# A change to a kernel

A Trainium2 kernel in Tile for eight cores. Each change is traced through the code before it is run; then its result is given, and at the end why.

## The inputs

From the reference program:

~~~python
kernel_name = 'mk_prb_d1_jaxref_r8_58ccf2'
~~~

The reference program's inputs, by name, type and shape, before any split over the cores:

~~~text
L0_attn_x: bfloat16 [2, 1024, 256]
L0_attn_W_q: bfloat16 [256, 256]
L0_attn_W_k: bfloat16 [256, 64]
L0_attn_W_v: bfloat16 [256, 64]
L0_attn_W_o: bfloat16 [256, 256]
L0_ffn_Wr: bfloat16 [256, 8]
L0_ffn_Wg: bfloat16 [8, 256, 256]
L0_ffn_Wu: bfloat16 [8, 256, 256]
L0_ffn_Wd: bfloat16 [8, 256, 256]
~~~

## The kernel

This version passes the check below.

~~~python
import math
import ml_dtypes
import numpy as np
import concourse.bass as bass
from concourse import mybir
BF = mybir.dt.bfloat16
F32 = mybir.dt.float32
ACT = mybir.ActivationFunctionType
ALU = mybir.AluOpType
AX = mybir.AxisListType
S = 1024
D = 256
NH = 16
NKV = 4
HD = 16
NE = 8
LIMIT = 7.0
EPS = 1e-5
def input_shard_spec():
    return {"L0_attn_x": ("core_a", None, None)}
def rope_tables():
    pos = np.arange(S, dtype=np.float64)
    half = HD // 2
    freq = 1.0 / 10000.0 ** (np.arange(half) / half)
    ang = pos[None, :] * freq[:, None]
    c = np.repeat(np.cos(ang), 2, axis=0)
    s = np.repeat(np.sin(ang), 2, axis=0)
    csk = np.tile(np.concatenate([c, s], 0), (4, 1))
    cos = np.tile(c, (8, 1))
    sin = np.tile(s, (8, 1))
    csk2 = np.concatenate([csk, csk], 1).astype(ml_dtypes.bfloat16)
    cs = np.stack([cos, sin], 1).astype(ml_dtypes.bfloat16)
    return csk2, cs
def kernel(tc, ins, outs):
    nc = tc.nc
    x_d = ins["L0_attn_x"]
    out_d = outs[0]
    csk_np, cs_np = rope_tables()
    csk_d = nc.inline_tensor(csk_np, name="rope_k")
    cs_d = nc.inline_tensor(cs_np, name="rope_q")
    id_d = nc.inline_tensor(np.eye(128).astype(ml_dtypes.bfloat16), name="ident128")
    from contextlib import ExitStack
    with ExitStack() as st:
        const = st.enter_context(tc.sbuf_pool(name="const", bufs=1))
        work = st.enter_context(tc.sbuf_pool(name="work", bufs=4))
        epool = st.enter_context(tc.sbuf_pool(name="epool", bufs=14))
        ps = st.enter_context(tc.psum_pool(name="ps", bufs=1))
        count = [0]
        def bank(b, shape, dt=F32):
            count[0] += 1
            return ps.tile(shape, dt, offset=2048 * b, name="ps%d" % count[0])
        x_sb = const.tile([128, 8, D], BF, name="x_sb")
        cs = const.tile([128, 2, 256], BF, name="cs")
        csk = const.tile([128, S], BF, name="csk")
        pid = nc.sync.partition_id()
        off = nc.sync.snap((pid % 4) * 256)
        def load_x(b, o):
            nc.sync.dma_start(out=x_sb[:, 2 * b:2 * b + 2, :], in_=x_d[0, bass.ds(o, 256), :].rearrange("(t p) d -> p t d", p=128))
        load_x(0, off)
        offs = [off] + [nc.sync.snap(((pid + b) % 4) * 256) for b in range(1, 4)]
        for b in range(1, 4):
            load_x(b, offs[b])
        nc.sync.dma_start(out=cs[:], in_=cs_d[:, :, bass.ds(off, 256)])
        nc.sync.dma_start(out=csk[:], in_=csk_d[:, bass.ds(off, S)])
        wq = const.tile([128, 2, D], BF, name="wq")
        wk = const.tile([128, 2, 64], BF, name="wk")
        wv = const.tile([128, 2, 64], BF, name="wv")
        wr = const.tile([128, 2, NE], BF, name="wr")
        wo = const.tile([128, 2, D], BF, name="wo")
        ident = const.tile([128, 128], BF, name="ident")
        kp = "(k p) n -> p k n"
        eps_t = const.tile([128, 1], F32, name="eps_t")
        junk = const.tile([128, 1], F32, name="junk")
        nc.vector.memset(eps_t[:], EPS)
        nc.scalar.activation(junk[:], eps_t[:], ACT.Exp)
        nc.scalar.dma_start(out=wq[:], in_=ins["L0_attn_W_q"].rearrange(kp, p=128))
        nc.scalar.dma_start(out=ident[:], in_=id_d[:, :])
        nc.scalar.dma_start(out=wk[:], in_=ins["L0_attn_W_k"].rearrange(kp, p=128))
        nc.sync.dma_start(out=wv[:], in_=ins["L0_attn_W_v"].rearrange(kp, p=128))
        nc.sync.dma_start(out=wr[:], in_=ins["L0_ffn_Wr"].rearrange(kp, p=128))
        wg = const.tile([128, NE, 2, D], BF, name="wg")
        wu = const.tile([128, NE, 2, D], BF, name="wu")
        wd = const.tile([128, NE, 2, D], BF, name="wd")
        ek = "e (k p) n -> p e k n"
        for e0 in range(0, NE, 2):
            for w, nm in ((wg, "L0_ffn_Wg"), (wu, "L0_ffn_Wu"), (wd, "L0_ffn_Wd")):
                nc.sync.dma_start(out=w[:, e0:e0 + 2], in_=ins[nm][e0:e0 + 2].rearrange(ek, p=128))
        nc.sync.dma_start(out=wo[:], in_=ins["L0_attn_W_o"].rearrange(kp, p=128))
        mhalf = const.tile([128, 1], F32, name="mhalf")
        ones = const.tile([128, 512], BF, name="ones")
        vaug = const.tile([128, 8, NKV, HD + 1], BF, name="vaug")
        wqa = const.tile([128, 2, NH, 2, HD], BF, name="wqa")
        wqb = const.tile([128, 2, NH, 2, HD], BF, name="wqb")
        wkx = const.tile([128, 2, NKV, 2, HD], BF, name="wkx")
        stats = const.tile([128, 8, 6], F32, name="stats")
        mv = const.tile([128, 8, 2], F32, name="mv")
        rstd = const.tile([128, 8], F32, name="rstd")
        kscale = const.tile([128, 2], F32, name="kscale")
        nmr = const.tile([128, 2], F32, name="nmr")
        xn = const.tile([128, 2, D], BF, name="xn")
        xnT = const.tile([128, 2, 256], BF, name="xnT")
        xT = const.tile([128, 2, S], BF, name="xT")
        csr = const.tile([128, 2, 256], BF, name="csr")
        wqc = const.tile([128, 2, D], BF, name="wqc")
        xs = const.tile([128, 6, D], BF, name="xs")
        wvc = const.tile([128, 2, 64], BF, name="wvc")
        kk = const.tile([128, S], BF, name="kk")
        qq = const.tile([128, 4, 256], BF, name="qq")
        lg = const.tile([128, 2, NE], F32, name="lg")
        wgt = const.tile([128, 2, NE], BF, name="wgt")
        wbc = const.tile([128, NE, 256], BF, name="wbc")
        act_t = const.tile([128, 2, NE, 2, 128], BF, name="act_t")
        fin = const.tile([128, 2, D], BF, name="fin")
        attn = const.tile([128, 2, NH, HD], BF, name="attn")
        every = const.tile([128, 2, 8, D], BF, name="every")
        avg = const.tile([128, 128], BF, name="avg")
        ones_f = const.tile([128, 128], F32, name="ones_f")
        def prep_consts():
            nc.gpsimd.memset(ones[:], 1.0)
            nc.gpsimd.memset(mhalf[:], -0.5)
            nc.gpsimd.memset(avg[:], 1.0 / D)
            nc.gpsimd.memset(ones_f[:], 1.0)
            nc.gpsimd.memset(vaug[:, :, :, HD:HD + 1], 1.0)
        def center_weights(b):
            cm = bank(b, [128, 384])
            for w, c0, n in ((wq, 0, D), (wk, D, 64), (wv, D + 64, 64)):
                for k in range(2):
                    nc.tensor.matmul(cm[:, c0:c0 + n], avg[:], w[:, k, :], start=(k == 0), stop=(k == 1))
            def center_q():
                nc.vector.tensor_tensor(wqc[:], wq[:], cm[:, 0:D].unsqueeze(1).to_broadcast([128, 2, D]), ALU.subtract)
            def center_k():
                out = wkx[:].rearrange("p k h u (i two) -> p k h u i two", two=2)
                w_p = wk[:].rearrange("p k (h i two) -> p k h i two", two=2, i=8)
                m_p = cm[:, D:D + 64].rearrange("p (h i two) -> p h i two", two=2, i=8)
                for k in range(2):
                    nc.vector.tensor_tensor(wkx[:, k, :, 0, :], wk[:, k].rearrange("p (h d) -> p h d", d=HD), cm[:, D:D + 64].rearrange("p (h d) -> p h d", d=HD), ALU.subtract)
                    nc.vector.tensor_tensor(out[:, k, :, 1, :, 0], m_p[:, :, :, 1], w_p[:, k, :, :, 1], ALU.subtract)
                    nc.vector.tensor_tensor(out[:, k, :, 1, :, 1], w_p[:, k, :, :, 0], m_p[:, :, :, 0], ALU.subtract)
            def center_v():
                nc.vector.tensor_tensor(wvc[:], wv[:], cm[:, D + 64:D + 128].unsqueeze(1).to_broadcast([128, 2, 64]), ALU.subtract)
            return center_q, center_k, center_v
        wqb_v = wqb[:].rearrange("p k h u (i two) -> p (k h) u i two", two=2)
        wq_p = wqc[:].rearrange("p k (h i two) -> p (k h) i two", two=2, i=8)
        def wqa_copy():
            wqa_v = wqa[:].rearrange("p k h u d -> p (k h) u d")
            wq_h = wqc[:].rearrange("p k (h d) -> p (k h) d", d=HD).unsqueeze(2).to_broadcast([128, 2 * NH, 2, HD])
            nc.vector.tensor_copy(out=wqa_v, in_=wq_h)
        def wqb_odd(eng, u):
            f = eng.copy if eng is nc.scalar else eng.tensor_copy
            f(out=wqb_v[:, :, u, :, 1], in_=wq_p[:, :, :, 0])
        def wqb_even(eng, u):
            eng.tensor_scalar(out=wqb_v[:, :, u, :, 0], in0=wq_p[:, :, :, 1], scalar1=-1.0, scalar2=None, op0=ALU.mult)
        def ln_stats(t):
            nc.vector.bn_stats(out=stats[:, t, :], in_=x_sb[:, t, :])
        def ln_aggr(t):
            nc.vector.bn_aggr(out=mv[:, t, :], in_=stats[:, t, :])
        def ln_rstd(t0, t1):
            nc.gpsimd.tensor_tensor(rstd[:, t0:t1], mv[:, t0:t1, 1], eps_t[:].to_broadcast([128, t1 - t0]), ALU.add)
            nc.gpsimd.tensor_tensor(rstd[:, t0:t1], rstd[:, t0:t1], mhalf[:].to_broadcast([128, t1 - t0]), ALU.pow)
        def key_scale(t):
            nc.gpsimd.tensor_scalar(out=kscale[:, t:t + 1], in0=rstd[:, t:t + 1], scalar1=0.25, scalar2=None, op0=ALU.mult)
        def scale_x(eng, t):
            eng.tensor_scalar(out=xs[:, t - 2, :], in0=x_sb[:, t, :], scalar1=rstd[:, t:t + 1], scalar2=None, op0=ALU.mult)
        def own_norm(eng):
            nc.vector.scalar_tensor_tensor(nmr[:], mv[:, 0:2, 0], -1.0, rstd[:, 0:2], ALU.mult, ALU.mult)
            for t in range(2):
                eng.tensor_scalar(out=xn[:, t, :], in0=x_sb[:, t, :], scalar1=rstd[:, t:t + 1], scalar2=nmr[:, t:t + 1], op0=ALU.mult, op1=ALU.add)
        def query_tables(b, t):
            dg = work.tile([128, 128], F32, tag="dg", name="dg")
            nc.vector.tensor_scalar(out=dg[:], in0=ident[:], scalar1=rstd[:, t:t + 1], scalar2=None, op0=ALU.mult)
            bc = bank(b, [128, 128])
            nc.tensor.matmul(bc[:], ones_f[:], dg[:], start=True, stop=True)
            nc.vector.tensor_tensor(csr[:, :, t * 128:(t + 1) * 128], cs[:, :, t * 128:(t + 1) * 128], bc[:].unsqueeze(1).to_broadcast([128, 2, 128]), ALU.mult)
        def transposes(b, dst, src, tiles, eng):
            n = len(tiles)
            pt = bank(b, [128, 2, n, 128], BF)
            for j, t in enumerate(tiles):
                for k in range(2):
                    nc.tensor.transpose(pt[:, k, j, :], src[:, t, k * 128:(k + 1) * 128], ident[:])
            view = pt[:].rearrange("p k t c -> p k (t c)")
            if eng is nc.scalar:
                eng.copy(out=dst, in_=view)
            else:
                eng.tensor_copy(out=dst, in_=view)
        def kproj(b, c0, n):
            pk = bank(b, [128, n])
            for k in range(2):
                nc.tensor.matmul(pk[:], wkx[:, k].rearrange("p h u d -> p (h u d)"), xT[:, k, c0:c0 + n], start=(k == 0), stop=(k == 1))
            return lambda: nc.vector.tensor_tensor(kk[:, c0:c0 + n], pk[:], csk[:, c0:c0 + n], ALU.mult)
        def vproj(b, t0, n):
            pv = bank(b, [128, n, 64])
            for t in range(n):
                for k in range(2):
                    nc.tensor.matmul(pv[:, t, :], xT[:, k, (t0 + t) * 128:(t0 + t + 1) * 128], wvc[:, k, :], start=(k == 0), stop=(k == 1))
            view = pv[:].rearrange("p t (g d) -> p t g d", d=HD)
            if t0 >= 2:
                return lambda: nc.vector.tensor_copy(out=vaug[:, t0:t0 + n, :, 0:HD], in_=view)
            rs = rstd[:, t0:t0 + n].unsqueeze(2).unsqueeze(3).to_broadcast([128, n, NKV, HD])
            return lambda: nc.vector.tensor_tensor(vaug[:, t0:t0 + n, :, 0:HD], view, rs, ALU.mult)
        def qproj(b, h, second):
            pq = bank(b, [128, 4, 128])
            src = wqb if second else wqa
            for rep in range(4):
                for k in range(2):
                    lhsT = src[:, k, rep * 4:rep * 4 + 4].rearrange("p h u d -> p (h u d)")
                    nc.tensor.matmul(pq[:, rep, :], lhsT, xT[:, k, h * 128:(h + 1) * 128], start=(k == 0), stop=(k == 1))
            q = work.tile([128, 4, 128], BF, tag="q%d" % second, bufs=2, name="q%d" % second)
            tab = csr[:, 1 if second else 0, h * 128:(h + 1) * 128].unsqueeze(1).to_broadcast([128, 4, 128])
            return q, lambda: nc.vector.tensor_tensor(q[:], pq[:], tab, ALU.mult)
        def qadd(h, qa, qb):
            nc.vector.tensor_tensor(qq[:, :, h * 128:(h + 1) * 128], qa[:], qb[:], ALU.add)
        def router_logits(b):
            prt = bank(b, [128, 3, NE])
            for t in range(2):
                for k in range(2):
                    nc.tensor.matmul(prt[:, t, :], xT[:, k, t * 128:(t + 1) * 128], wr[:, k, :], start=(k == 0), stop=(k == 1))
            for k in range(2):
                nc.tensor.matmul(prt[:, 2, :], ones[:, 0:128], wr[:, k, :], start=(k == 0), stop=(k == 1))
            rt = const.tile([128, 3, NE], F32, name="rt")
            mx = const.tile([128, 2, 8], F32, name="mx")
            negm = const.tile([128, 2], F32, name="negm")
            nm1 = const.tile([128, 2], F32, name="nm1")
            nc.vector.tensor_copy(out=rt[:], in_=prt[:])
            nc.vector.tensor_scalar(out=negm[:], in0=mv[:, 0:2, 0], scalar1=-1.0, scalar2=None, op0=ALU.mult)
            for t in range(2):
                nc.vector.scalar_tensor_tensor(lg[:, t, :], rt[:, 2, :], negm[:, t:t + 1], rt[:, t, :], ALU.mult, ALU.add)
            nc.vector.tensor_tensor(lg[:], lg[:], rstd[:, 0:2].unsqueeze(2).to_broadcast([128, 2, NE]), ALU.mult)
            for t in range(2):
                nc.vector.max(out=mx[:, t, :], in_=lg[:, t, :])
            nc.vector.tensor_scalar(out=nm1[:], in0=mx[:, :, 0], scalar1=-1.0, scalar2=None, op0=ALU.mult)
            return mx, nm1
        def router_exp(nm1):
            ex = const.tile([128, 2, NE], F32, name="ex")
            for t in range(2):
                nc.scalar.activation(ex[:, t, :], lg[:, t, :], ACT.Exp, bias=nm1[:, t:t + 1], scale=1.0)
            return ex
        def router_weights(mx, ex):
            msk = const.tile([128, 2, NE], F32, name="msk")
            den2 = const.tile([128, 2], F32, name="den2")
            for t in range(2):
                nc.vector.scalar_tensor_tensor(msk[:, t, :], lg[:, t, :], mx[:, t, 1:2], ex[:, t, :], ALU.is_ge, ALU.mult)
            nc.vector.tensor_reduce(out=den2[:], in_=msk[:], axis=AX.X, op=ALU.add)
            nc.vector.reciprocal(den2[:], den2[:])
            nc.vector.tensor_tensor(wgt[:], msk[:], den2[:].unsqueeze(2).to_broadcast([128, 2, NE]), ALU.mult)
        w_dram = st.enter_context(tc.tile_pool(name="dram", bufs=1, space=bass.MemoryType.DRAM)).tile([NE, 256], BF, name="w_dram")
        def w_broadcast(b):
            pw = bank(b, [NE, 256])
            for t in range(2):
                nc.tensor.matmul(pw[:, t * 128:(t + 1) * 128], wgt[:, t, :], ident[:], start=True, stop=True)
            wT = const.tile([NE, 256], BF, name="wT")
            nc.vector.tensor_scalar(out=wT[:], in0=pw[:], scalar1=0.5, scalar2=None, op0=ALU.mult)
            nc.sync.dma_start(out=w_dram[:, :], in_=wT[:])
            nc.sync.dma_start(out=wbc[:], in_=w_dram[:, :].unsqueeze(0).to_broadcast([128, NE, 256]))
        def ffn_mm(p, b=7):
            h, e = divmod(p, NE)
            gu = bank(b, [128, 2, 2, 128])
            for m, w in enumerate((wg, wu)):
                for c in range(2):
                    for k in range(2):
                        nc.tensor.matmul(gu[:, m, c, :], w[:, e, k, c * 128:(c + 1) * 128], xnT[:, k, h * 128:(h + 1) * 128], start=(k == 0), stop=(k == 1))
            return gu
        def ffn_evac(p, gu):
            g = work.tile([128, 2, 2, 128], BF, tag="gu", name="gu_sb")
            nc.vector.tensor_copy(out=g[:], in_=gu[:])
            return g
        def ffn_tanh(g):
            t = work.tile([128, 2, 128], F32, tag="t", name="t")
            nc.scalar.activation(t[:], g[:, 0], ACT.Tanh, scale=0.5)
            return t
        def ffn_uw(p, g, eng):
            h, e = divmod(p, NE)
            uw = work.tile([128, 2, 128], BF, tag="uw", name="uw")
            wb = wbc[:, e, h * 128:(h + 1) * 128].unsqueeze(1).to_broadcast([128, 2, 128])
            eng.tensor_tensor(uw[:], g[:, 1], wb, ALU.mult)
            return uw
        def ffn_gate(g, t):
            a = work.tile([128, 2, 128], BF, tag="a", name="a")
            nc.vector.scalar_tensor_tensor(a[:], t[:], 1.0, g[:, 0], ALU.add, ALU.mult)
            nc.vector.tensor_scalar(out=a[:], in0=a[:], scalar1=2 * LIMIT, scalar2=-2 * LIMIT, op0=ALU.min, op1=ALU.max)
            return a
        def ffn_act(p, a, uw, eng):
            h, e = divmod(p, NE)
            eng.tensor_tensor(act_t[:, h, e], a[:], uw[:], ALU.mult)
        DS = D - HD
        def down(p, o):
            h, e = divmod(p, NE)
            for c in range(2):
                nc.tensor.matmul(o, act_t[:, h, e, c, :], wd[:, e, c, 0:DS], start=False, stop=True, skip_group_check=True)
        def scores(s):
            h, kt = divmod(s, 8)
            bufs = [bank(2 * ((2 * s + j) % 3), [128, 2, 512]) for j in range(2)]
            for g in range(4):
                p0 = 32 * g
                nc.tensor.matmul(bufs[g // 2][:, g % 2, :], kk[p0:p0 + 32, kt * 128:(kt + 1) * 128], qq[p0:p0 + 32, :, h * 128:(h + 1) * 128], start=True, stop=True)
            return bufs
        def expo(sc, kt):
            e = epool.tile([128, 2, 4, 128], BF, tag="e", name="e")
            nc.scalar.activation(e[:].rearrange("p g r q -> p (g r q)"), sc[:].rearrange("p g q -> p (g q)"), ACT.Exp, scale=kscale[:, kt:kt + 1] if kt < 2 else 0.25)
            return e
        def av_step(step, e, av):
            kt, pair = divmod(step % 16, 2)
            for gi in range(2):
                g = 2 * pair + gi
                for rep in range(4):
                    hd = rep * 4 + g
                    nc.tensor.matmul(av[:, hd * (HD + 1):(hd + 1) * (HD + 1)], e[:, gi, rep, :], vaug[:, kt, g, :], start=(step % 16 == 0 and gi == 0 and rep == 0), stop=True, skip_group_check=True)
        NA = NH * (HD + 1)
        def attn_norm(h, av):
            view = av[:, 0:NA].rearrange("p (n d) -> p n d", d=HD + 1)
            rec = work.tile([128, NH], F32, tag="rec", name="rec")
            nc.vector.reciprocal(rec[:], view[:, :, HD])
            nc.vector.tensor_tensor(attn[:, h], view[:, :, 0:HD], rec[:].unsqueeze(2).to_broadcast([128, NH, HD]), ALU.mult)
        def attn_out(h, av, b1, b2):
            o = av[:, NA:512]
            def tail_columns():
                o2 = bank(b2, [128, HD])
                for e in range(NE):
                    for c in range(2):
                        nc.tensor.matmul(o2[:], act_t[:, h, e, c, :], wd[:, e, c, DS:D], start=(e == 0 and c == 0), stop=False)
                return o2
            o2 = tail_columns() if b1 != b2 else None
            pt = bank(b1, [128, 2, 128], BF)
            flat = attn[:, h].rearrange("p n d -> p (n d)")
            for k in range(2):
                nc.tensor.transpose(pt[:, k, :], flat[:, k * 128:(k + 1) * 128], ident[:])
            aT = work.tile([128, 2, 128], BF, tag="aT", name="aT")
            nc.vector.tensor_copy(out=aT[:], in_=pt[:])
            for k in range(2):
                nc.tensor.matmul(o, aT[:, k, :], wo[:, k, 0:DS], start=False, stop=True, skip_group_check=True)
            o2 = o2 or tail_columns()
            for k in range(2):
                nc.tensor.matmul(o2[:], aT[:, k, :], wo[:, k, DS:D], start=False, stop=(k == 1))
            nc.vector.tensor_tensor(fin[:, h, 0:DS], o, x_sb[:, h, 0:DS], ALU.add)
            nc.vector.tensor_tensor(fin[:, h, DS:D], o2[:], x_sb[:, h, DS:D], ALU.add)
        def exchange(h):
            with tc.collective(replica_groups=[list(range(8))], shared_outs=[every[:, h]], sems=1) as cc:
                (recv,) = cc.sems
                cc.remote_dma_broadcast_einops(every[:, h], fin[:, h], remote_sem=recv, repeat="R p f -> S p R f")
                cc.wait_inc(recv, 16, acquire=[every[:, h]])
            nc.sync.dma_start(out=out_d.rearrange("b (r t p) d -> t p (b r) d", p=128, t=2)[h], in_=every[:, h])
        E = mybir.EngineType
        with tc.manual_schedule(engines={E.PE, E.Activation, E.DVE, E.Pool}):
            prep_consts()
            warm = bank(0, [128, 512])
            for _ in range(5):
                nc.tensor.matmul(warm[:], ones[:, 0:128], ones[:], start=True, stop=True)
            center_q, center_k, center_v = center_weights(1)
            center_q()
            ln_stats(0)
            ln_aggr(0)
            ln_rstd(0, 1)
            key_scale(0)
            transposes(4, xT[:, :, 0:256], x_sb, [0, 1], nc.scalar)
            wqa_copy()
            wqb_even(nc.vector, 0)
            wqb_even(nc.vector, 1)
            wqb_odd(nc.scalar, 0)
            wqb_odd(nc.scalar, 1)
            qa, qam = qproj(6, 0, 0)
            qb, qbm = qproj(7, 0, 1)
            query_tables(3, 0)
            center_k()
            k0 = kproj(5, 0, 256)
            qam()
            qbm()
            k0()
            qadd(0, qa, qb)
            es = {}
            sc = scores(0)
            for t in range(1, 4):
                ln_stats(t)
            for t in range(1, 4):
                ln_aggr(t)
            ln_rstd(1, 4)
            key_scale(1)
            center_v()
            es[0] = expo(sc[0], 0)
            vm = vproj(6, 0, 2)
            nsc = scores(1)
            es[1] = expo(sc[1], 0)
            sc = nsc
            for t in range(2, 4):
                scale_x(nc.vector, t)
            vm()
            transposes(7, xT[:, :, 256:512], xs, [0, 1], nc.vector)
            for t in range(4, 8):
                ln_stats(t)
            km = kproj(6, 256, 256)
            es[2] = expo(sc[0], 1)
            km()
            nsc = scores(2)
            es[3] = expo(sc[1], 1)
            sc = nsc
            for t in range(4, 8):
                ln_aggr(t)
            ln_rstd(4, 8)
            for t in range(4, 8):
                scale_x(nc.vector if t > 5 else nc.gpsimd, t)
            es[4] = expo(sc[0], 2)
            nsc = scores(3)
            es[5] = expo(sc[1], 2)
            sc = nsc
            transposes(7, xT[:, :, 512:1024], xs, [2, 3, 4, 5], nc.vector)
            km2 = kproj(6, 512, 512)
            km2()
            own_norm(nc.gpsimd)
            vm = vproj(7, 2, 6)
            vm()
            transposes(6, xnT[:], xn, [0, 1], nc.vector)
            nsc = None
            ffn = {2: [0], 3: [1], 4: [2, 3], 5: [4], 6: [5, 6], 7: [7]}
            for w in range(8, 16):
                ffn[w] = [w]
            evacs, tanhs, posts, downs = [], [], [], []
            av = None
            todo = list(range(6))
            done_av = False
            def mm(ps_):
                for i, p in enumerate(ps_):
                    if i:
                        evac_all()
                    evacs.append((p, ffn_mm(p)))
            def evac_all():
                for p, gu in evacs:
                    g = ffn_evac(p, gu)
                    tanhs.append((p, g))
                evacs.clear()
            def tanh_all(eng):
                for p, g in tanhs:
                    t = ffn_tanh(g)
                    posts.append((p, g, t))
                tanhs.clear()
            def post_all(eng):
                for p, g, t in posts:
                    uw = ffn_uw(p, g, eng)
                    a = ffn_gate(g, t)
                    ffn_act(p, a, uw, eng)
                    downs.append(p)
                posts.clear()
            mm(ffn[2])
            for w in range(3, 16):
                es[2 * w] = expo(sc[0], w % 8)
                if w == 3:
                    av = bank(6, [128, 512])
                elif w == 9:
                    attn_norm(0, av)
                elif w == 10:
                    av = bank(6, [128, 512])
                eng = nc.vector if w in (10, 11, 12, 15) else nc.gpsimd
                evac_all()
                ready = list(downs)
                if w != 3:
                    post_all(eng)
                n = 3 if w < 15 else 4
                lim = 16 if w < 10 else 32
                for s_ in [s for s in todo[:n] if s < lim]:
                    av_step(s_, es[s_], av)
                    todo.remove(s_)
                if w < 15:
                    nsc = scores(w + 1)
                es[2 * w + 1] = expo(sc[1], w % 8)
                sc = nsc
                todo += [2 * w, 2 * w + 1]
                tanh_all(eng)
                if w == 3:
                    mx, nm1 = router_logits(7)
                    ex = router_exp(nm1)
                    router_weights(mx, ex)
                    w_broadcast(7)
                if w in (5, 6):
                    second = w - 5
                    if not second:
                        query_tables(7, 1)
                    qx = qproj(7, 1, second)
                    qx[1]()
                    if second:
                        qadd(1, qa, qx[0])
                    qa = qx[0]
                if w == 9:
                    ready = list(downs)
                for p in ready:
                    if (p < 8) == (w < 10):
                        down(p, av[:, NA:512])
                        downs.remove(p)
                if w == 9:
                    attn_out(0, av, 7, 7)
                    exchange(0)
                mm(ffn[w] if w < 15 else [])
                if w == 14:
                    mm([])
            gu = ffn_mm(15, 0)
            for s_ in todo:
                av_step(s_, es[s_], av)
            g = ffn_evac(15, gu)
            t = ffn_tanh(g)
            posts.append((15, g, t))
            attn_norm(1, av)
            post_all(nc.vector)
            for p in downs:
                down(p, av[:, NA:512])
            attn_out(1, av, 4, 2)
            exchange(1)
~~~

## The check

Each version is built for the chip and then run in the instruction-level simulator with its race detector on. The run must end, and the outputs must be finite and agree with the reference within bounds. A version can fail by a data race, a semaphore race, a deadlock, NaN or inf, wrong values, a read of memory that it has not written, or a refusal by the build. The simulator fills memory that was never written with NaN and refuses most reads of bytes that still belong to an earlier tile. Tile gives a tile its slot at its first write; tiles of one tag take their slots in the order in which the code first writes them, while other ready work may be reordered; a deadlock over slots is found when the kernel is built.

## Change 1, to the kernel above

~~~diff
--- before.py
+++ after.py
@@ -76,7 +76,7 @@
         nc.scalar.dma_start(out=wq[:], in_=ins["L0_attn_W_q"].rearrange(kp, p=128))
         nc.scalar.dma_start(out=ident[:], in_=id_d[:, :])
         nc.scalar.dma_start(out=wk[:], in_=ins["L0_attn_W_k"].rearrange(kp, p=128))
-        nc.sync.dma_start(out=wv[:], in_=ins["L0_attn_W_v"].rearrange(kp, p=128))
+        nc.scalar.dma_start(out=wv[:], in_=ins["L0_attn_W_v"].rearrange(kp, p=128))
         nc.sync.dma_start(out=wr[:], in_=ins["L0_ffn_Wr"].rearrange(kp, p=128))
         wg = const.tile([128, NE, 2, D], BF, name="wg")
         wu = const.tile([128, NE, 2, D], BF, name="wu")
@@ -123,12 +123,14 @@
             nc.gpsimd.memset(vaug[:, :, :, HD:HD + 1], 1.0)
         def center_weights(b):
             cm = bank(b, [128, 384])
-            for w, c0, n in ((wq, 0, D), (wk, D, 64), (wv, D + 64, 64)):
+            def means(w, c0, n):
                 for k in range(2):
                     nc.tensor.matmul(cm[:, c0:c0 + n], avg[:], w[:, k, :], start=(k == 0), stop=(k == 1))
             def center_q():
+                means(wq, 0, D)
                 nc.vector.tensor_tensor(wqc[:], wq[:], cm[:, 0:D].unsqueeze(1).to_broadcast([128, 2, D]), ALU.subtract)
             def center_k():
+                means(wk, D, 64)
                 out = wkx[:].rearrange("p k h u (i two) -> p k h u i two", two=2)
                 w_p = wk[:].rearrange("p k (h i two) -> p k h i two", two=2, i=8)
                 m_p = cm[:, D:D + 64].rearrange("p (h i two) -> p h i two", two=2, i=8)
@@ -137,6 +139,7 @@
                     nc.vector.tensor_tensor(out[:, k, :, 1, :, 0], m_p[:, :, :, 1], w_p[:, k, :, :, 1], ALU.subtract)
                     nc.vector.tensor_tensor(out[:, k, :, 1, :, 1], w_p[:, k, :, :, 0], m_p[:, :, :, 0], ALU.subtract)
             def center_v():
+                means(wv, D + 64, 64)
                 nc.vector.tensor_tensor(wvc[:], wv[:], cm[:, D + 64:D + 128].unsqueeze(1).to_broadcast([128, 2, 64]), ALU.subtract)
             return center_q, center_k, center_v
         wqb_v = wqb[:].rearrange("p k h u (i two) -> p (k h) u i two", two=2)
@@ -346,21 +349,22 @@
                 nc.tensor.matmul(warm[:], ones[:, 0:128], ones[:], start=True, stop=True)
             center_q, center_k, center_v = center_weights(1)
             center_q()
+            transposes(4, xT[:, :, 0:256], x_sb, [0, 1], nc.scalar)
             ln_stats(0)
             ln_aggr(0)
             ln_rstd(0, 1)
             key_scale(0)
-            transposes(4, xT[:, :, 0:256], x_sb, [0, 1], nc.scalar)
             wqa_copy()
+            center_k()
+            k0 = kproj(5, 0, 256)
             wqb_even(nc.vector, 0)
             wqb_even(nc.vector, 1)
+            center_v()
             wqb_odd(nc.scalar, 0)
             wqb_odd(nc.scalar, 1)
             qa, qam = qproj(6, 0, 0)
+            query_tables(3, 0)
             qb, qbm = qproj(7, 0, 1)
-            query_tables(3, 0)
-            center_k()
-            k0 = kproj(5, 0, 256)
             qam()
             qbm()
             k0()
@@ -373,7 +377,6 @@
                 ln_aggr(t)
             ln_rstd(1, 4)
             key_scale(1)
-            center_v()
             es[0] = expo(sc[0], 0)
             vm = vproj(6, 0, 2)
             nsc = scores(1)
~~~

### Trace

1. The diff, in order.
 - The `wv` load moves from `nc.sync` to `nc.scalar`; same tile and shape.
 - `center_weights`: the six averaging matmuls into `cm` (bank 1, 1536 bytes) become `means(w, c0, n)`, called inside `center_q`, `center_k`, `center_v`.
 - Schedule: `transposes(4, ...)` (bank 4) goes ahead of `ln_stats(0)`; `center_k()` and `kproj(5, 0, 256)` (bank 5) go after `wqa_copy()`; `center_v()` goes after the two `wqb_even` calls; `query_tables(3, 0)` (bank 3) goes ahead of `qproj(7, 0, 1)`.
 - The late `center_v()` after `key_scale(1)` is removed.

2. The `wv` load. Can ACT issue it, and does the reader still wait? The Trainium skill's DMA page lists plain copies from SP and ACT as HWDGE, both on the same 16 engines. The source is `[128, 2, 64]` bf16 without cast or transpose. The first reader is `means(wv, D + 64, 64)` on PE, then the subtract on DVE; both depend on tile `wv`, whose writer is now another queue, and Tile generates that wait. The load is written before the manual block and depends on nothing, so ACT likely issues it ahead of the xT copy. No problem here.

3. Names and coverage of `means`. `cm`, `avg` and the weights are in scope. The calls are `(wq, 0, 256)`, `(wk, 256, 64)`, `(wv, 320, 64)`: columns 0-255, 256-319, 320-383, the same as the removed loop. Each subtract reads only its own columns: `cm[:, 0:D]`, `cm[:, D:D + 64]`, `cm[:, D + 64:D + 128]`. Each is written by the call just above it. `avg` comes from `prep_consts()`, first in the block. No column is read unwritten.

4. Accumulation in bank 1. Does `start=(k == 0)` for `wk` destroy the `wq` means? The PSUM page of the Trainium skill says `first_mm` clears bits over the bank but not data. For wq, k=0 overwrites and k=1 adds, closing the group before wk k=0 starts; wv follows the same way. No other PE write to bank 1 falls between k=0 and k=1 of any group. The sums are intact.

5. PE now writes bank 1 while DVE has just read it. Could `means(wk)` collide with the `center_q` subtract? Columns differ but the bank is shared, and the skill makes that an error if simultaneous. Both accesses are to tile `cm`, and Tile serializes any same-bank pair of two engines within a tensor. So `means(wk)` waits for the `center_q` subtract, and `means(wv)` for the six `center_k` operations. The collision is excluded, at the price of new PE-on-DVE waits to be checked for a cycle.

6. Walk of the queues as written.
 - PE: warm, means wq, four transposes, means wk, kproj 5, means wv, qproj 6, bc matmul, qproj 7, scores(0).
 - DVE: center_q, stats 0, aggr 0, wqa copy, center_k, wqb_even twice, center_v, dg, csr, qam, qbm, k0, qadd.
 - ACT: xT copy, wqb_odd twice, expo. Pool: constants, rstd 0, key scale 0.
 - Means wk needs center_q (earlier on DVE). Kproj needs center_k and the xT copy; center_k needs means wk, which precedes kproj. Means wv needs center_k on DVE. Center_v needs means wv, whose PE predecessor kproj needs nothing after center_k on DVE. Qproj 6 needs wqa; bc needs dg, which needs rstd 0 from Pool, which needs aggr 0. Qproj 7 needs wqb_even and wqb_odd. csr needs bc; qam needs qproj 6 and csr. Every edge points to an earlier entry, so no cycle forms.

7. Bank reuse. `scores(0)` takes banks 0-1 and 2-3. Bank 1 previously stayed with `cm` until the late `center_v`; now its last reader precedes `qadd` on DVE. Bank 3 is freed by csr. `scores(1)` takes 4-5 and 0-1: bank 4 is freed by the ACT copy, bank 5 by `k0()`. `vproj(6, 0, 2)` reuses bank 6 after `qam()`. No tile is read after its successor's write.

8. Moved reads. `kproj(5, ...)` reads all of `wkx`: u=0 and both parities of u=1 are written for k=0 and 1. `qproj` only builds the `csr` view; `qam` and `qbm` read it after `query_tables`. `vproj` reads `wvc`, written earlier. `transposes` uses raw `x_sb` and `ident`, independent of the statistics. `dg` has its own tag, so its earlier place does not disturb the q0 and q1 order.

9. Weighing: the riskiest new access is `means(wk)` writing bank 1 beside the DVE read of `cm[:, 0:D]`. The same-tensor bank serialization closes it, and the queue walk shows that the resulting waits are acyclic. The values are computed from the same operands. The forecast is a pass.

Verdict before the run: it passes the check (chance of passing: 93 in 100).

### Result

The version passed the check.

## Why change 1 passed

A near version deadlocked:

~~~text
concourse.bass_interp.DeadlockException: Deadlock detected!
Tile ps8_253 (needed by I-255, InstMatmult from kernel.py::297) is waiting for a slot of tag 'offset=0 bytes=4096 bufs=1 align_bytes=32' of pool 'ps' (bufs=1); live tiles on the bytes of that tag's free slots: ps2_193.
If tiles on the same bytes must be live at the same time, give one of them other bytes, for example with offset= or a larger ring window.
Core 0, ins I-256, InstMatmult from kernel.py::297 deadlocked waiting for instruction I-255, InstMatmult from kernel.py::297 to start in instruction I-256
[cut]
~~~

From that version to this one:

~~~diff
--- before.py
+++ after.py
@@ -360,4 +360,5 @@
             wqb_even(nc.vector, 0)
             wqb_even(nc.vector, 1)
+            center_v()
             wqb_odd(nc.scalar, 0)
             wqb_odd(nc.scalar, 1)
@@ -377,5 +378,4 @@
             ln_rstd(1, 4)
             key_scale(1)
-            center_v()
             es[0] = expo(sc[0], 0)
             vm = vproj(6, 0, 2)
~~~

The easiest place to break was the life of `cm` in bank 1. In this change `means(wk, D, 64)` and `means(wv, D + 64, 64)` no longer run up front. They run on PE inside `center_k` and `center_v`, so `cm` stays live until `center_v` has both written and read its last 64 columns.

`scores(0)` needs `bank(0, [128, 2, 512])`, 4096 bytes at offset 0, which covers banks 0 and 1. The line that keeps it right is `center_v()` between the `wqb_even` and `wqb_odd` calls: the `wv` matmuls then stand before those of `sc = scores(0)` on PE, and their subtract stands before `qadd` on DVE.

The near version differs only there, with `center_v()` after `key_scale(1)`. Its PE order puts the `scores(0)` matmul ahead of `means(wv, ...)`, while that matmul waits for the bytes that `cm` holds until `center_v` is done. The message fits: the tag is `offset=0 bytes=4096`, and the live tile is `ps2_193`. That name is `cm`'s, since `bank` counts `warm` as ps1 and `cm` as ps2; the waiting tile, ps8, is the first scores buffer. The rule comes from the message and from the order fixed by `manual_schedule`.

The trace in hindsight. The forecast was right. Steps 6 and 7 decided it: the PE list puts means wv before scores(0), and step 7 notes that `cm`'s last reader now precedes `qadd`. Step 7's "Bank 1 previously stayed with `cm` until the late `center_v`" is true of the old code, so it stands, but step 7 never says that the old placement was safe because the `wv` matmuls were issued up front, ahead of those of `scores(0)` on PE. The column ranges 0-255, 256-319, 320-383 and the bank pairs 0-1, 2-3, 4-5 recount correctly. The result settles the doubts about a cycle and about the bank-1 accesses in the simulator; the chip was not run.

To carry over. When matmuls into a PSUM tile are deferred in a manually ordered kernel, check that the tile's last write stands, on the matmul queue, before the first instruction there that needs a later tile over its bytes, and that its last read waits for nothing behind that instruction.
